# A change to a kernel

A Trainium2 kernel in raw Bass for eight cores. Each change is traced through the code before it is run; then its result is given, and at the end why.

## The inputs

From the reference program:

~~~python
kernel_name = 'mk_sandwich_d1_jaxref_4096_957ae6'
~~~

The reference program's inputs, by name, type and shape, before any split over the cores:

~~~text
L0_attn_u: float32 [4, 4096, 4096]
L0_attn_Lambda_ri: float32 [64, 2]
L0_attn_p_ri: float32 [64, 2]
L0_attn_q_ri: float32 [64, 2]
L0_attn_Vc_ri: float32 [64, 64, 2]
L0_attn_Ct_ri: float32 [1, 64, 2]
L0_attn_Bp: float32 [64, 1]
L0_attn_D: float32 [1]
L0_attn_log_step: float32 [1]
L0_ffn_gate_qweight: int32 [512, 11008]
L0_ffn_gate_scales: float32 [32, 11008]
L0_ffn_gate_qzeros: int32 [32, 1376]
L0_ffn_gate_g_idx: int32 [4096]
L0_ffn_up_qweight: int32 [512, 11008]
L0_ffn_up_scales: float32 [32, 11008]
L0_ffn_up_qzeros: int32 [32, 1376]
L0_ffn_up_g_idx: int32 [4096]
L0_ffn_down_qweight: int32 [1376, 4096]
L0_ffn_down_scales: float32 [86, 4096]
L0_ffn_down_qzeros: int32 [86, 512]
L0_ffn_down_g_idx: int32 [11008]
~~~

## The kernel

This version passes the check below. Parts that the changes do not touch are left out, as marked.

~~~python
import numpy as np
import ml_dtypes
import concourse.bass as bass
import concourse.mybir as mybir
from concourse.bass_utils import run_bass_kernel_spmd
F32 = mybir.dt.float32
BF16 = mybir.dt.bfloat16
U16 = mybir.dt.uint16
AF = mybir.ActivationFunctionType
ALU = mybir.AluOpType
P = 128
D = 4096
TOK = 2048
NT = TOK // P
INTER = 11008
NCH = INTER // P
EPS = 1e-5
NPL = 4
NG = 8
NBANK = 5
GB = [5, 6, 3, 4]
UB = [0, 1, 2, 7]
XSB = 7
NGRP = 22
RING = 4
NMG = 8
NKB = 11
TGW = 16384
UNITS = [(mg, kb) for mg in range(NMG) for kb in range(NKB)]
REM = [(0, 0), (2, 0), (0, 1), (2, 1), (1, 0), (1, 1)]
def inter_order():
    out = []
    for c in range(NCH):
        p = np.arange(P)
        if c < 80:
            kb, r = divmod(c, 8)
            s, h = divmod(r, 2)
            out.append(1024 * kb + 8 * p + 4 * h + s)
        else:
            third, nib = REM[c - 80]
            out.append(10240 + 2 * (128 * third + p) + nib)
    return np.concatenate(out)
def build_program():
    nc = bass.Bass("TRN2", target_bir_lowering=False)
    def dram_in(name, shape, dt):
        return nc.dram_tensor(name, list(shape), dt, kind="ExternalInput")
    x_h = dram_in("x", [TOK, D], F32)
    sp_h = dram_in("ssm", [P, 12], F32)
# ... lines 49 to 57 left out
    zq_h = {m: dram_in("zq" + m, [P, 736], U16) for m in "gu"}
    qd_h = dram_in("qwd", [NMG, NKB, P, 1024], U16)
    sd_h = dram_in("scd", [NCH, D], F32)
    zqd_h = dram_in("zqd", [P, 688], U16)
# ... lines 62 to 64 left out
    out_h = nc.dram_tensor("out", [TOK, D], F32, kind="ExternalOutput")
    x1_h = nc.dram_tensor("x1_scr", [TOK, D], F32, kind="Internal")
    kpad_h = nc.dram_tensor("kpad_scr", [4224], BF16, kind="Internal")
    zc_h = {m: nc.dram_tensor("zc_" + m, [NCH, D], U16, kind="Internal") for m in "gu"}
    zcd_h = nc.dram_tensor("zc_d", [NCH, D], U16, kind="Internal")
    hs_h = nc.dram_tensor("h_scr", [4, P, NCH, 512], BF16, kind="Internal")
    wd_h = nc.dram_tensor("wd_scr", [NMG, P, NCH, 512], BF16, kind="Internal")
    base = (nc.sbuf_base + 31) // 32 * 32
    top = nc.sbuf_top
    def sba(name, shape, dt, at):
        nbytes = int(np.prod(shape[1:])) * mybir.dt.size(dt)
        assert at % 32 == 0 and base + at + nbytes <= top, (name, at, nbytes)
        return nc.alloc_sbuf_tensor_at(name, list(shape), dt, offset=base + at)
    def run(start, end):
        cur = [start]
        def place(name, shape, dt):
            at = (cur[0] + 31) // 32 * 32
            cur[0] = at + int(np.prod(shape[1:])) * mybir.dt.size(dt)
            assert cur[0] <= end, (name, cur[0], end)
            return sba(name, shape, dt, at)
        return place
    XT = 3936
# ... lines 87 to 91 left out
    mv1, mv2, mv3, mv4 = (keep(f"mv{i}", [P, 2 * NT], F32) for i in (1, 2, 3, 4))
    nm1, nm2, nm3, nm4 = (keep(f"nm{i}", [P, NT], F32) for i in (1, 2, 3, 4))
# ... lines 94 to 98 left out
    st4 = [keep(f"st4_{i}", [P, 48], F32) for i in range(4)]
    xt = sba("xt", [P, 65536], BF16, XT)
    xps = xt[:].ap[0][0]
    def xt_ap(col, dims):
        return bass.AP(xt[:].tensor, xt[:].offset + col, [[xps, P]] + dims)
    def ubf(c):
        return xt[:, 3 * TGW + c * 512 + 256:3 * TGW + c * 512 + 384]
    def uT(c):
        return xt[:, 3 * TGW + c * 512 + 384:3 * TGW + c * 512 + 512]
    pa = run(XT, XT + 32768)
    tan = pa("tan_s", [P, 2048], F32)
    dd = pa("dd", [P, 2048], F32)
    den = pa("den", [P, 2048], F32)
    rr = pa("rr", [P, 2048], F32)
# ... lines 113 to 125 left out
    sig = pb("sig", [P, 1], F32)
    nsig = pb("nsig", [P, 1], F32)
    lam = pb("lam", [P, 2], F32)
    l2 = pb("l2", [P, 1], F32)
    sc1 = pb("sc1", [P, 1], F32)
# ... lines 131 to 165 left out
    hb = sba("hb", [P, NCH * 512], BF16, XT)
    orow = [sba(f"orow{i}", [P, D], F32, at) for i, at in
            enumerate([XT + 88064, XT + 104448, R0 + 8192, R0 + 24576])]
    xrow = [sba("xrow0", [P, D], F32, R0 + 40960), sba("xrow1", [P, D], F32, XT + 120832)]
    xlast = [sba(f"xlast{i}", [P, D], F32, XT + 16384 * i) for i in range(2)]
    ring = [sba(f"ring{i}", [P, 2048], BF16, R0 + 57344 + 4096 * i) for i in range(RING)]
    pbank = [nc.psum_tensor(f"pb{i}", [P, 512], F32).__enter__() for i in range(8)]
    def pbf(i):
        return pbank[i][:].bitcast(BF16)
    def colap(t, off, dims, rows=P):
        a = t[:]
        return bass.AP(a.tensor, a.offset + off, [[a.ap[0][0], rows]] + dims)
    def twice(t, n):
        return colap(t, 0, [[0, 2], [1, n]])
    sems = {}
    for nm in ["d_par", "d_tn0", "d_tn1", "d_tn2", "d_tn3", "d_tab", "d_id", "d_z", "d_zst", "d_kp", "d_t0", "d_t1", "d_t2", "d_t3",
               "d_x00", "d_x01", "d_x10", "d_x11", "d_x20", "d_x21",
               "d_x1s0", "d_x1s1",
               "d_g0", "d_g1", "d_u0", "d_u1", "d_wl", "d_h85", "d_wst", "d_hst",
               "d_hl0", "d_hl1", "d_hl2", "d_hl3",
               "d_r0", "d_r1", "d_r2", "d_r3", "d_xw0", "d_xw1", "d_xe0", "d_xe1",
               "p_a", "p_u", "p_conv", "p_xs", "p_g", "p_up", "p_d",
               "v_seq", "v_a", "v_dd", "v_vec", "v_rec", "v_z", "v_s1", "v_y", "v_s2", "v_x1", "v_s3",
               "v_wg", "v_wu", "v_wd", "v_h", "v_s4", "v_f",
               "a_seq", "a_a", "a_s1", "a_un", "a_uT", "a_r2", "a_nbx", "a_x1n", "a_xt",
               "a_silu", "a_ev", "a_f"]:
        sems[nm] = nc.alloc_semaphore(name=nm)
    for q in range(NGRP):
        sems[f"d_h{q}"] = nc.alloc_semaphore(name=f"d_h{q}")
    for tt in range(4):
        for q in range(4):
            sems[f"d_o{tt}_{q}"] = nc.alloc_semaphore(name=f"d_o{tt}_{q}")
    S = type("S", (), sems)
    d_x = [[S.d_x00, S.d_x01], [S.d_x10, S.d_x11], [S.d_x20, S.d_x21]]
    d_tn = [S.d_tn0, S.d_tn1, S.d_tn2, S.d_tn3]
    d_t = [S.d_t0, S.d_t1, S.d_t2, S.d_t3]
    d_x1s = [S.d_x1s0, S.d_x1s1]
    d_w = {"g": [S.d_g0, S.d_g1], "u": [S.d_u0, S.d_u1]}
    d_hl = [S.d_hl0, S.d_hl1, S.d_hl2, S.d_hl3]
    d_r = [S.d_r0, S.d_r1, S.d_r2, S.d_r3]
    d_xw = [S.d_xw0, S.d_xw1]
    d_xe = [S.d_xe0, S.d_xe1]
    d_o = [[sems[f"d_o{tt}_{q}"] for q in range(4)] for tt in range(4)]
    d_h = [sems[f"d_h{q}"] for q in range(NGRP)]
    v_w = {"g": S.v_wg, "u": S.v_wu}
    p_c = {"g": S.p_g, "u": S.p_up}
    seen = {}
    def W(eng, tag, sem, val):
        if val <= 0 or seen.get((tag, sem.name), 0) >= val:
            return
        seen[(tag, sem.name)] = val
        eng.wait_ge(sem, val)
    def n_g(t, g):
        return NG * t + NG - g
    def tg_outer(m, i):
        return (m == "g" and i == 0) or (m == "u" and i == NCH - 1)
    def n_plane(m, i, s):
        if s == NPL - 1:
            return 7 * i + 7
        return 7 * i + (4 + s if tg_outer(m, i) else 1 + s)
    def n_bank(m, i, tg):
        if tg_outer(m, i) and tg < 3:
            return 7 * i + tg + 1
        return 7 * i + 4 + tg
    def n_wgrp(M, q):
        return 25 * M + (25 if q == NGRP - 1 else q + 1)
    def n_obank(M, tt):
        return 25 * M + 22 + tt
    def extra(i):
        return 1 <= i <= 6
    def units_by(i):
        return min(len(UNITS), i + 1 + min(i, 6))
    blk = nc.Block().__enter__()
    @blk.sync
    def _(sy):
# ... lines 241 to 252 left out
        def load_x(t):
            for h in range(2):
                sy.dma_start(out=xb[t % 3][:, 2048 * h:2048 * h + 2048],
                             in_=bass.AP(x_h, t * P * D + 2048 * h, [[D, P], [1, 2048]])
                             ).then_inc(d_x[t % 3][h], 16)
# ... lines 258 to 271 left out
        def store_x1(t, h):
            sy.wait_ge(S.v_x1, 4 * t + 2 * h + 2)
            sy.dma_start(out=bass.AP(x1_h, t * P * D + 2048 * h, [[D, P], [1, 2048]]),
                         in_=xb[t % 3][:, 2048 * h:2048 * h + 2048]
                         ).then_inc(d_x1s[h], 16)
        def load_w(m, i):
            W(sy, "sy", v_w[m], NPL * (i - 1))
            ds = d_w[m][i % 2]
            sy.dma_start(out=qw[m][i % 2][:],
                         in_=bass.AP(qw_h[m], i * P * 1024, [[1024, P], [1, 1024]])
                         ).then_inc(ds, 16)
            sy.dma_start(out=sc[m][i % 2][:],
                         in_=bass.AP(sc_h[m], i * D, [[512, 8], [0, 16], [1, 512]])
                         ).then_inc(ds, 16)
            sy.dma_start(out=zz[m][i % 2][:],
                         in_=bass.AP(zc_h[m], i * D, [[512, 8], [0, 16], [1, 512]])
                         ).then_inc(ds, 16)
# ... lines 289 to 294 left out
        for m_ in range(NT):
            store_x1(m_, 0)
            store_x1(m_, 1)
            if m_ + 3 < NT:
                for h in range(2):
                    sy.wait_ge(d_x1s[h], 16 * (m_ + 1))
                sy.wait_ge(S.a_x1n, 4 * m_ + 4)
                load_x(m_ + 3)
            if m_ == NT - 3:
                sy.wait_ge(S.d_zst, 48)
                for h in range(2):
                    sy.wait_ge(d_x1s[h], 16 * (m_ + 1))
                sy.wait_ge(S.a_x1n, 4 * m_ + 4)
                load_w("g", 0)
            if m_ == NT - 2:
                for h in range(2):
                    sy.wait_ge(d_x1s[h], 16 * (m_ + 1))
                sy.wait_ge(S.a_x1n, 4 * m_ + 4)
                load_w("u", 0)
        for h in range(2):
            sy.wait_ge(d_x1s[h], 16 * NT)
        sy.wait_ge(S.a_x1n, 4 * NT)
        def load_unit(u):
            mg, kb = UNITS[u]
# ... lines 319 to 338 left out
        def store_unit(u):
            mg, kb = UNITS[u]
            n = 8 if kb < 10 else 6
            sy.wait_ge(S.v_wd, NPL * (u + 1))
            sy.dma_start(out=bass.AP(wd_h, mg * P * NCH * 512 + 8 * kb * 512,
                                     [[NCH * 512, P], [1, 512 * n]]),
                         in_=wdo[:, 0:512 * n]).then_inc(S.d_wst, 16)
        def store_h(i):
            sy.wait_ge(S.v_h, 4 * i + 4)
            sy.dma_start(out=bass.AP(hs_h, 512 * i, [[NCH * 512, P], [P * NCH * 512, 4], [1, 512]]),
                         in_=hT[:].rearrange("p (a b) -> p a b", a=4)).then_inc(S.d_hst, 16)
        def load_ring(n):
            M, q = divmod(n, NGRP)
            if n >= RING:
                W(sy, "sy", S.p_d, n_wgrp((n - RING) // NGRP, (n - RING) % NGRP))
            wide = min(4, NCH - 4 * q) * 512
            sy.dma_start(out=ring[n % RING][:, 0:wide],
                         in_=bass.AP(wd_h, (M % NMG) * P * NCH * 512 + q * 2048,
                                     [[NCH * 512, P], [1, wide]])
                         ).then_inc(d_r[n % RING], 16)
        def load_h(b, q):
            wide = min(4, NCH - 4 * q) * 512
            sy.dma_start(out=hb[:, q * 2048:q * 2048 + wide],
                         in_=bass.AP(hs_h, b * P * NCH * 512 + q * 2048,
                                     [[NCH * 512, P], [1, wide]])
                         ).then_inc(d_h[q], 16)
# ... lines 365 to 389 left out
        for tg in range(4):
            sy.wait_ge(S.v_h, 4 * (NCH - 1) + tg + 1)
            sy.dma_start(out=bass.AP(hs_h, tg * P * NCH * 512 + 512 * (NCH - 1),
                                     [[NCH * 512, P], [1, 512]]),
                         in_=hT[:, 512 * tg:512 * tg + 512]).then_inc(d_hl[tg], 16)
        nh = 0
        for n in range(RING, 4 * NMG * NGRP):
            load_ring(n)
            if n == NGRP - 2:
                for tg in range(4):
                    sy.wait_ge(d_hl[tg], 16)
                sy.dma_start(out=hb[:, 512 * (NCH - 1):512 * NCH],
                             in_=bass.AP(hs_h, 512 * (NCH - 1), [[NCH * 512, P], [1, 512]])
                             ).then_inc(S.d_h85, 16)
            b, k = divmod(n - RING + NGRP, NMG * NGRP)
            if 1 <= b <= 3 and k <= 2 * NGRP:
                while nh < min(NGRP * b, NGRP * (b - 1) + 4 * (k + 1) // 5):
                    load_h(b, nh % NGRP)
                    nh += 1
    @blk.gpsimd
    def _(g):
        for h in range(2):
            g.wait_ge(d_x1s[h], 16 * NT)
        g.wait_ge(S.p_up, 7 * NCH)
        g.wait_ge(S.v_h, 4 * NCH)
        g.wait_ge(S.d_wst, 16 * len(UNITS))
        def load_xrow(j, q):
            g.dma_start(out=xrow[j % 2][:, 1024 * q:1024 * q + 1024],
                        in_=bass.AP(x1_h, j * P * D + 1024 * q, [[D, P], [1, 1024]])
                        ).then_inc(d_xw[j % 2], 16)
        def store_out(j, q):
            g.wait_ge(S.v_f, 2 * j + q // 2 + 1)
            g.dma_start(out=bass.AP(out_h, j * P * D + 1024 * q, [[D, P], [1, 1024]]),
                        in_=orow[j % 4][:, 1024 * q:1024 * q + 1024]
                        ).then_inc(d_o[j % 4][q], 16)
        for tt in range(2):
            for q in range(4):
                g.wait_ge(S.p_d, n_wgrp(1, 8 * tt + 2 * q + 1))
                load_xrow(tt, q)
        for b in range(3):
            for tt in range(2):
                g.wait_ge(S.v_f, 2 * (4 * b + tt) + 2)
                for q in range(4):
                    g.wait_ge(S.p_d, n_wgrp(NMG * (b + 1), 8 * tt + 2 * q + 1))
                    load_xrow(4 * b + tt + 2, q)
                    if q == 3:
                        store_out(4 * b + tt, 0)
            for q in range(4):
                for tt in range(2 if q == 0 else 0, 4):
                    if q > 0:
                        g.wait_ge(S.p_d, n_wgrp(NMG * (b + 1) + q, 3 + 4 * tt))
                    store_out(4 * b + tt, q)
            for tt in range(2):
                for q in range(4):
                    g.wait_ge(S.p_d, n_wgrp(NMG * (b + 1) + 4, 8 * tt + 2 * q + 1))
                    load_xrow(4 * b + 4 + tt, q)
        for k in range(2):
            for q in range(4):
                g.wait_ge(S.p_d, n_wgrp(4 * NMG - 1, 3 + 4 * k + q))
                g.dma_start(out=xlast[k][:, 1024 * q:1024 * q + 1024],
                            in_=bass.AP(x1_h, (14 + k) * P * D + 1024 * q, [[D, P], [1, 1024]])
                            ).then_inc(d_xe[k], 16)
        for tt in range(4):
            for q in range(4):
                store_out(12 + tt, q)
        for tt in range(4):
            for q in range(4):
                g.wait_ge(d_o[tt][q], 64)
    @blk.scalar
    def _(sc_):
        seq = 0
        for p in range(4):
            sc_.dma_start(out=tan[64:128, 512 * p:512 * p + 512],
                          in_=bass.AP(tan_h, 2048 + 512 * p, [[0, 64], [1, 512]])
                          ).then_inc(d_tn[p], 16)
        sc_.wait_ge(S.d_par, 48)
        sc_.activation(out=step[:], in_=ssm[:, 10:11], func=AF.Exp).then_inc(S.a_a, 1)
        for p in range(4):
            sc_.wait_ge(S.v_dd, p + 1)
            sc_.activation(out=den[:, 512 * p:512 * p + 512], in_=dd[:, 512 * p:512 * p + 512],
                           func=AF.Square).then_inc(S.a_a, 1)
        def norm_u(t):
            nonlocal seq
            sc_.wait_ge(S.v_s1, t + 1)
            sc_.activation(out=r1[:, t:t + 1], in_=mv1[:, 2 * t + 1:2 * t + 2], func=AF.Ln,
                           bias=eps_t[:, 0:1]).then_inc(S.a_seq, 1)
            seq += 1
            sc_.wait_ge(S.a_seq, seq)
            sc_.activation(out=r1[:, t:t + 1], in_=r1[:, t:t + 1], func=AF.Exp,
                           scale=-0.5).then_inc(S.a_seq, 1)
            seq += 1
            sc_.wait_ge(S.a_seq, seq)
            sc_.mul(b1[:, t:t + 1], nm1[:, t:t + 1], r1[:, t:t + 1]).then_inc(S.a_seq, 1)
            seq += 1
            sc_.mul(s1[:, t:t + 1], ssm[:, 11:12], r1[:, t:t + 1]).then_inc(S.a_s1, 1)
            sc_.wait_ge(S.a_seq, seq)
            W(sc_, "a", S.p_u, NG * t)
            for h in (1, 0):
                sc_.activation(out=xt_ap(3 * TGW + 383 + 8192 * h, [[512, 16], [-1, 128]]),
                               in_=xb[t % 3][:, 2048 * h:2048 * h + 2048].rearrange(
                                   "p (a b) -> p a b", a=16),
                               func=AF.Identity, scale=r1[:, t:t + 1],
                               bias=b1[:, t:t + 1]).then_inc(S.a_un, 1)
        def copy_u(t, g):
            W(sc_, "a", S.p_u, n_g(t, g))
            if t > 0:
                W(sc_, "a", S.p_conv, n_g(t - 1, g))
            sc_.activation(out=xt_ap(3 * TGW + 4 * g * 512 + 384, [[512, 4], [1, 128]]),
                           in_=pbf(5 + g % 2)[:, 0:512].rearrange("p (a b) -> p a b", a=4),
                           func=AF.Identity).then_inc(S.a_uT, 1)
        def copy_x(t, s):
            sc_.wait_ge(S.p_xs, 4 * t + s + 1)
            W(sc_, "a", S.d_zst, 48)
            if t == NT - 2:
                W(sc_, "a", S.p_u, NG * NT)
            if t == NT - 1:
                W(sc_, "a", S.p_conv, NG * NT)
            sc_.activation(out=xt_ap((t // 4) * TGW + s * 512 + (t % 4) * 128,
                                     [[2048, 8], [1, 128]]),
                           in_=pbf(XSB).rearrange("p (a b) -> p a b", a=8),
                           func=AF.Identity).then_inc(S.a_xt, 1)
        def scale_y(t):
            nonlocal seq
            sc_.wait_ge(S.v_s2, t + 1)
            sc_.activation(out=r2[:, t:t + 1], in_=mv2[:, 2 * t + 1:2 * t + 2], func=AF.Ln,
                           bias=eps_t[:, 0:1]).then_inc(S.a_seq, 1)
            seq += 1
            sc_.wait_ge(S.a_seq, seq)
            sc_.activation(out=r2[:, t:t + 1], in_=r2[:, t:t + 1], func=AF.Exp,
                           scale=-0.5).then_inc(S.a_r2, 1)
            sc_.wait_ge(S.a_r2, t + 1)
            sc_.mul(nbx[:, t:t + 1], nm2[:, t:t + 1], r2[:, t:t + 1]).then_inc(S.a_nbx, 1)
        def norm_x1(t):
            nonlocal seq
            sc_.wait_ge(S.v_s3, t + 1)
            sc_.activation(out=r3[:, t:t + 1], in_=mv3[:, 2 * t + 1:2 * t + 2], func=AF.Ln,
                           bias=eps_t[:, 0:1]).then_inc(S.a_seq, 1)
            seq += 1
            sc_.wait_ge(S.a_seq, seq)
            sc_.activation(out=r3[:, t:t + 1], in_=r3[:, t:t + 1], func=AF.Exp,
                           scale=-0.5).then_inc(S.a_seq, 1)
            seq += 1
            sc_.wait_ge(S.a_seq, seq)
            sc_.mul(b3[:, t:t + 1], nm3[:, t:t + 1], r3[:, t:t + 1]).then_inc(S.a_seq, 1)
            seq += 1
            sc_.wait_ge(S.a_seq, seq)
        def part_x1(t, q):
            W(sc_, "a", S.p_xs, 4 * t + q - 1)
            sc_.activation(out=x1n[q % 2][:], in_=xb[t % 3][:, 1024 * q:1024 * q + 1024],
                           func=AF.Identity, scale=r3[:, t:t + 1],
                           bias=b3[:, t:t + 1]).then_inc(S.a_x1n, 1)
        norm_u(0)
        for g in range(NG - 1, -1, -1):
# ... lines 543 to 569 left out
            if t >= 1:
                copy_x(t - 1, 2)
            if more:
                copy_u(t + 1, 1)
            if t >= 1:
                copy_x(t - 1, 3)
            if more:
                copy_u(t + 1, 0)
        for i in range(NCH):
            for tg in range(4):
                sc_.wait_ge(S.p_g, n_bank("g", i, tg))
                W(sc_, "a", S.v_h, 4 * (i - 1) + tg + 1)
                sc_.activation(out=silu[tg][:], in_=pbank[GB[tg]][:],
                               func=AF.Silu).then_inc(S.a_silu, 1)
        for b in range(4):
            for mg in range(NMG):
                M = b * NMG + mg
                banks = GB if M % 2 == 0 else UB
                for tt in range(4):
                    sc_.wait_ge(S.p_d, n_obank(M, tt))
                    if M == 0:
                        W(sc_, "a", S.p_up, 7 * NCH)
                        for tg in range(4):
                            W(sc_, "a", d_hl[tg], 16)
                    if mg % 2 == 0:
                        W(sc_, "a", d_o[tt][mg // 2], 16 * b)
                    sc_.activation(out=orow[tt][:, 512 * mg:512 * mg + 512],
                                   in_=pbank[banks[tt]][:],
                                   func=AF.Identity).then_inc(S.a_ev, 1)
            for tt in range(4):
                j = 4 * b + tt
                sc_.wait_ge(S.v_s4, j + 1)
                sc_.activation(out=r4[:, j:j + 1], in_=mv4[:, 2 * j + 1:2 * j + 2], func=AF.Ln,
                               bias=eps_t[:, 0:1]).then_inc(S.a_seq, 1)
                seq += 1
                sc_.wait_ge(S.a_seq, seq)
                sc_.activation(out=r4[:, j:j + 1], in_=r4[:, j:j + 1], func=AF.Exp,
                               scale=-0.5).then_inc(S.a_seq, 1)
                seq += 1
                sc_.wait_ge(S.a_seq, seq)
                W(sc_, "a", S.a_nbx, j + 1)
                sc_.activation(out=c4[:, j:j + 1], in_=nm4[:, j:j + 1], func=AF.Identity,
                               scale=r4[:, j:j + 1], bias=nbx[:, j:j + 1]).then_inc(S.a_seq, 1)
                seq += 1
                sc_.wait_ge(S.a_seq, seq)
                for h in range(2):
                    half = orow[tt][:, 2048 * h:2048 * h + 2048]
                    sc_.activation(out=half, in_=half, func=AF.Identity,
                                   scale=r4[:, j:j + 1], bias=c4[:, j:j + 1]).then_inc(S.a_f, 1)
    @blk.vector
    def _(v):
        seq = 0
        def self_tick(inst):
            nonlocal seq
            inst.then_inc(S.v_seq, 1)
            seq += 1
        self_tick(v.memset(eps_t[:], EPS))
        self_tick(v.memset(vr2[:], 0.0))
        self_tick(v.memset(vd2[:], 0.0))
        v.wait_ge(S.a_a, 1)
        self_tick(v.tensor_scalar(out=sig[:], in0=step[:], scalar1=0.5, scalar2=None, op0=ALU.mult))
        self_tick(v.tensor_scalar(out=nsig[:], in0=step[:], scalar1=-0.5, scalar2=None, op0=ALU.mult))
        v.wait_ge(S.v_seq, seq)
        v.tensor_scalar(out=lam[:], in0=ssm[:, 0:2], scalar1=sig[:, 0:1], scalar2=None,
                        op0=ALU.mult).then_inc(S.v_a, 1)
        v.wait_ge(S.v_a, 1)
        for p in range(4):
            v.wait_ge(d_tn[p], 32)
            v.tensor_scalar(out=dd[:, 512 * p:512 * p + 512], in0=tan[:, 512 * p:512 * p + 512],
                            scalar1=lam[:, 1:2], scalar2=None,
                            op0=ALU.subtract).then_inc(S.v_dd, 1)
        self_tick(v.tensor_tensor(out=l2[:], in0=lam[:, 0:1], in1=lam[:, 0:1], op=ALU.mult))
        self_tick(v.tensor_tensor(out=sc1[:], in0=lam[:, 0:1], in1=nsig[:], op=ALU.mult))
        v.wait_ge(S.p_a, 1)
        self_tick(v.tensor_copy(out=ssm[:, 6:8], in_=pbank[1][:, 0:2]))
        l_re = colap(ssm, 2, [[2, 2], [0, 2]])
        l_im = colap(ssm, 3, [[2, 2], [0, 2]])
        q_re = colap(ssm, 6, [[0, 2], [2, 2]])
        q_im = colap(ssm, 7, [[0, 2], [2, 2]])
        v.wait_ge(S.v_seq, seq)
        def p22(i):
            return colap(pr4[i], 0, [[2, 2], [1, 2]])
        self_tick(v.tensor_tensor(out=p22(0), in0=l_re, in1=q_re, op=ALU.mult))
        self_tick(v.tensor_tensor(out=p22(1), in0=l_im, in1=q_im, op=ALU.mult))
        self_tick(v.tensor_tensor(out=p22(2), in0=l_re, in1=q_im, op=ALU.mult))
        self_tick(v.tensor_tensor(out=p22(3), in0=l_im, in1=q_re, op=ALU.mult))
        v.wait_ge(S.v_seq, seq)
        v_re = colap(vab, 0, [[2, 4]])
        v_im = colap(vab, 1, [[2, 4]])
        self_tick(v.tensor_tensor(out=v_re, in0=pr4[0][:], in1=pr4[1][:], op=ALU.add))
        self_tick(v.tensor_tensor(out=v_im, in0=pr4[2][:], in1=pr4[3][:], op=ALU.subtract))
        v.wait_ge(S.v_seq, seq)
        for h in range(2):
            lo, hi = 64 * h, 64 * h + 64
            self_tick(v.tensor_scalar(out=vr2[lo:hi, 8 * h:8 * h + 8], in0=vab[lo:hi, :],
                                      scalar1=sc1[lo:hi, 0:1], scalar2=None, op0=ALU.mult))
            self_tick(v.tensor_scalar(out=vd2[lo:hi, 8 * h:8 * h + 8:2], in0=vab[lo:hi, 1:8:2],
                                      scalar1=sig[lo:hi, 0:1], scalar2=None, op0=ALU.mult))
            v.tensor_scalar(out=vd2[lo:hi, 8 * h + 1:8 * h + 8:2], in0=vab[lo:hi, 0:8:2],
                            scalar1=nsig[lo:hi, 0:1], scalar2=None,
                            op0=ALU.mult).then_inc(S.v_vec, 1)
        def stats_x(t):
            for h in range(2):
                v.wait_ge(d_x[t % 3][h], 16 * (t // 3 + 1))
                for k in range(4 * h, 4 * h + 4):
                    self_tick(v.bn_stats(out=st1[t % 2][:, 6 * k:6 * k + 6],
                                         in_=xb[t % 3][:, 512 * k:512 * k + 512]))
            v.wait_ge(S.v_seq, seq)
            self_tick(v.bn_aggr(out=mv1[:, 2 * t:2 * t + 2], in_=st1[t % 2][:]))
            v.wait_ge(S.v_seq, seq)
            v.tensor_scalar(out=nm1[:, t:t + 1], in0=mv1[:, 2 * t:2 * t + 1], scalar1=-1.0,
                            scalar2=None, op0=ALU.mult).then_inc(S.v_s1, 1)
        for p in range(4):
            cut = slice(512 * p, 512 * p + 512)
            v.wait_ge(S.a_a, 2 + p)
            self_tick(v.tensor_scalar(out=den[:, cut], in0=den[:, cut], scalar1=l2[:, 0:1],
                                      scalar2=None, op0=ALU.add))
            v.wait_ge(S.v_seq, seq)
            self_tick(v.reciprocal(out=rr[:, cut], in_=den[:, cut]))
            v.wait_ge(S.v_seq, seq)
            v.tensor_tensor(out=dr[:, cut], in0=dd[:, cut], in1=rr[:, cut],
                            op=ALU.mult).then_inc(S.v_rec, 1)
        stats_x(0)
        v.wait_ge(S.p_a, 2)
        self_tick(v.tensor_copy(out=kk[:], in_=pbank[0][:, 0:256]))
        def kc(k):
            return colap(kk, k, [[8, 32]])
        tq = tab128[:, 0:32]
        v.wait_ge(S.d_tab, 32)
        v.wait_ge(S.v_seq, seq)
        self_tick(v.tensor_scalar(out=w1[:], in0=kc(6), scalar1=1.0, scalar2=None, op0=ALU.add))
        self_tick(v.tensor_tensor(out=ta[1][:], in0=kc(7), in1=kc(7), op=ALU.mult))
        self_tick(v.tensor_tensor(out=ta[2][:], in0=kc(2), in1=kc(4), op=ALU.mult))
        self_tick(v.tensor_tensor(out=ta[3][:], in0=kc(3), in1=kc(5), op=ALU.mult))
        self_tick(v.tensor_tensor(out=ta[4][:], in0=kc(2), in1=kc(5), op=ALU.mult))
        self_tick(v.tensor_tensor(out=ta[5][:], in0=kc(3), in1=kc(4), op=ALU.mult))
        v.wait_ge(S.v_seq, seq)
        self_tick(v.tensor_tensor(out=ta[0][:], in0=w1[:], in1=w1[:], op=ALU.mult))
        self_tick(v.tensor_tensor(out=ta[6][:], in0=ta[2][:], in1=ta[3][:], op=ALU.subtract))
        self_tick(v.tensor_tensor(out=ta[7][:], in0=ta[4][:], in1=ta[5][:], op=ALU.add))
        v.wait_ge(S.v_seq, seq)
        self_tick(v.tensor_tensor(out=nn[:], in0=ta[0][:], in1=ta[1][:], op=ALU.add))
        self_tick(v.tensor_tensor(out=ta[2][:], in0=ta[6][:], in1=w1[:], op=ALU.mult))
        self_tick(v.tensor_tensor(out=ta[3][:], in0=ta[7][:], in1=kc(7), op=ALU.mult))
        self_tick(v.tensor_tensor(out=ta[4][:], in0=ta[7][:], in1=w1[:], op=ALU.mult))
        self_tick(v.tensor_tensor(out=ta[5][:], in0=ta[6][:], in1=kc(7), op=ALU.mult))
        v.wait_ge(S.v_seq, seq)
        self_tick(v.reciprocal(out=rn[:], in_=nn[:]))
        self_tick(v.tensor_tensor(out=ta[0][:], in0=ta[2][:], in1=ta[3][:], op=ALU.add))
        self_tick(v.tensor_tensor(out=ta[1][:], in0=ta[4][:], in1=ta[5][:], op=ALU.subtract))
        v.wait_ge(S.v_seq, seq)
# ... lines 721 to 729 left out
        v.tensor_tensor(out=aa[0][:], in0=kr[:], in1=ta[4][:], op=ALU.subtract).then_inc(S.v_a, 1)
        v.tensor_tensor(out=aa[1][:], in0=ki[:], in1=ta[5][:], op=ALU.add).then_inc(S.v_a, 1)
        v.wait_ge(S.p_a, 3)
        self_tick(v.tensor_tensor(out=m12[:, 0:256], in0=pbank[2][0:32, 0:256],
                                  in1=tab32[:, 96:352], op=ALU.mult))
        v.tensor_tensor(out=m12[:, 256:512], in0=pbank[2][0:32, 0:256],
                        in1=tab32[:, 352:608], op=ALU.mult).then_inc(S.v_a, 1)
        v.wait_ge(S.p_a, 4)
        v.tensor_copy(out=ktb[:], in_=pbank[3][0:32, 0:P]).then_inc(S.v_a, 1)
        def unpack_z():
            v.wait_ge(S.d_z, 48)
            for m in "gu":
# ... lines 742 to 757 left out
                v.tensor_scalar(out=zu[m][:], in0=zu[m][:], scalar1=1, scalar2=None,
                                op0=ALU.add).then_inc(S.v_z, 1)
            for s in range(4):
                self_tick(v.tensor_scalar(
# ... lines 762 to 764 left out
            v.tensor_scalar(out=zud[:], in0=zud[:], scalar1=1, scalar2=None,
                            op0=ALU.add).then_inc(S.v_z, 1)
        def stats_y(t):
            v.wait_ge(S.v_seq, seq)
            self_tick(v.bn_aggr(out=mv2[:, 2 * t:2 * t + 2], in_=st2[t % 2][:]))
            v.wait_ge(S.v_seq, seq)
            v.tensor_scalar(out=nm2[:, t:t + 1], in0=mv2[:, 2 * t:2 * t + 1], scalar1=-1.0,
                            scalar2=None, op0=ALU.mult).then_inc(S.v_s2, 1)
        def make_x1(t):
            v.wait_ge(S.a_r2, t + 1)
            W(v, "v", S.a_un, 2 * t + 2)
            for q in range(4):
                cut = xb[t % 3][:, 1024 * q:1024 * q + 1024]
                v.scalar_tensor_tensor(out=cut, in0=yb[:, 1024 * q:1024 * q + 1024],
                                       scalar=r2[:, t:t + 1], in1=cut,
                                       op0=ALU.mult, op1=ALU.add).then_inc(S.v_x1, 1)
                v.wait_ge(S.v_x1, 4 * t + q + 1)
                for k in (2 * q, 2 * q + 1):
# ... lines 783 to 787 left out
            v.tensor_scalar(out=nm3[:, t:t + 1], in0=mv3[:, 2 * t:2 * t + 1], scalar1=-1.0,
                            scalar2=None, op0=ALU.mult).then_inc(S.v_s3, 1)
        def take_y(t):
            v.wait_ge(S.a_s1, t + 1)
            for g in range(NG - 1, -1, -1):
                n = n_g(t, g)
                cut = yb[:, 512 * g:512 * g + 512]
                v.wait_ge(S.p_conv, n)
                v.scalar_tensor_tensor(out=cut, in0=xb[t % 3][:, 512 * g:512 * g + 512],
                                       scalar=s1[:, t:t + 1],
                                       in1=pbank[(n - 1) % NBANK][:],
                                       op0=ALU.mult, op1=ALU.add).then_inc(S.v_y, 1)
                v.wait_ge(S.v_y, n)
                self_tick(v.bn_stats(out=st2[t % 2][:, 6 * g:6 * g + 6], in_=cut))
        def pair(t, at=0):
            return t[:, at:at + 1024].rearrange("p (a b) -> p a b", a=2)
        def unpack(out, src, s):
            self_tick(v.tensor_scalar(out=out, in0=src, scalar1=4 * s, scalar2=15,
                                      op0=ALU.logical_shift_right, op1=ALU.bitwise_and))
# ... lines 807 to 825 left out
        def deq_unit(u):
            mg, kb = UNITS[u]
            w, w16 = wdo, wdo.bitcast(U16)
            v.wait_ge(S.d_wl, sum(48 if UNITS[x][1] < 10 else 112 for x in range(u + 1)))
            W(v, "v", S.d_wst, 16 * u)
            if kb < 10:
                for s0 in (0, 2):
# ... lines 833 to 838 left out
                    for s in (s0, s0 + 1):
                        v.wait_ge(S.v_seq, seq - 1 + s - s0)
                        v.tensor_tensor(out=pair(w, 1024 * s), in0=pair(w, 1024 * s),
                                        in1=twice(sd, 512), op=ALU.mult).then_inc(S.v_wd, 1)
                return
            for s in (0, 1):
# ... lines 845 to 857 left out
            for s in (0, 1):
                v.tensor_tensor(out=w[:, 1024 * s:1024 * s + 1024],
                                in0=w[:, 1024 * s:1024 * s + 1024],
                                in1=sd[:, 0:1024], op=ALU.mult).then_inc(S.v_wd, 1)
            for s in (2, 3):
                v.tensor_tensor(out=w[:, 512 * s + 1024:512 * s + 1536],
                                in0=w[:, 512 * s + 1024:512 * s + 1536],
                                in1=sd[:, 1024:1536], op=ALU.mult).then_inc(S.v_wd, 1)
        def make_h(i):
            if i > 0:
                v.wait_ge(S.d_hst, 16 * i)
            for tg in range(4):
                v.wait_ge(S.a_silu, 4 * i + tg + 1)
                v.wait_ge(S.p_up, n_bank("u", i, tg))
                v.tensor_tensor(out=hT[:, 512 * tg:512 * tg + 512], in0=silu[tg][:],
                                in1=pbank[UB[tg]][:], op=ALU.mult).then_inc(S.v_h, 1)
        for t in range(NT + 1):
            if t >= 1:
# ... lines 876 to 883 left out
                deq("g", 0)
            if t < NT:
                take_y(t)
        deq("u", 0)
        done = 0
        for i in range(NCH):
            if i > 0:
                deq("g", i)
                make_h(i - 1)
                deq("u", i)
            for u in range(done, units_by(i)):
                deq_unit(u)
            done = units_by(i)
        make_h(NCH - 1)
        for b in range(4):
            for mg in range(NMG):
                M = b * NMG + mg
                for tt in range(4):
                    v.wait_ge(S.a_ev, 4 * M + tt + 1)
                    self_tick(v.bn_stats(out=st4[tt][:, 6 * mg:6 * mg + 6],
                                         in_=orow[tt][:, 512 * mg:512 * mg + 512]))
            for tt in range(4):
                j = 4 * b + tt
                v.wait_ge(S.v_seq, seq)
                self_tick(v.bn_aggr(out=mv4[:, 2 * j:2 * j + 2], in_=st4[tt][:]))
                v.wait_ge(S.v_seq, seq)
                v.tensor_scalar(out=nm4[:, j:j + 1], in0=mv4[:, 2 * j:2 * j + 1], scalar1=-1.0,
                                scalar2=None, op0=ALU.mult).then_inc(S.v_s4, 1)
            for tt in range(4):
                j = 4 * b + tt
                if j < 14:
                    row = xrow[j % 2]
                    v.wait_ge(d_xw[j % 2], 64 * (j // 2 + 1))
                else:
                    row = xlast[j - 14]
                    v.wait_ge(d_xe[j - 14], 64)
                for h in range(2):
                    half = orow[tt][:, 2048 * h:2048 * h + 2048]
                    v.wait_ge(S.a_f, 2 * j + h + 1)
                    v.tensor_tensor(out=half, in0=half,
                                    in1=row[:, 2048 * h:2048 * h + 2048],
                                    op=ALU.add).then_inc(S.v_f, 1)
    @blk.tensor
    def _(te):
        te.wait_ge(S.d_par, 48)
        te.matmul(pbank[1][:, 0:1], vct[:, 0:P], bp[:], start=True, stop=True)
        te.matmul(pbank[1][:, 1:2], vct[:, P:2 * P], bp[:], start=True,
                  stop=True).then_inc(S.p_a, 1)
        te.wait_ge(S.v_vec, 2)
        for p in range(4):
            te.wait_ge(S.v_rec, p + 1)
            for l0 in range(4 * p, 4 * p + 4):
                o = pbank[0][:, 16 * l0:16 * l0 + 16]
                te.matmul(o, rr[:, P * l0:P * l0 + P], vr2[:], start=True, stop=False)
                inst = te.matmul(o, dr[:, P * l0:P * l0 + P], vd2[:], start=False, stop=True)
        inst.then_inc(S.p_a, 1)
        te.wait_ge(S.d_tab, 32)
        te.wait_ge(S.v_a, 3)
        te.matmul(pbank[2][0:32, 0:256], aa[0][:], tab128[:, 32:288], start=True, stop=False)
        te.matmul(pbank[2][0:32, 0:256], aa[1][:], tab128[:, 288:544], start=False,
                  stop=True).then_inc(S.p_a, 1)
        te.wait_ge(S.v_a, 4)
        for k, gk in enumerate((0, 1, 2, 2)):
            inst = te.matmul(pbank[3][0:32, 0:P], tab32[:, 32 * gk:32 * gk + 32],
                             m12[:, P * k:P * k + P], start=(k == 0), stop=(k == 3))
        inst.then_inc(S.p_a, 1)
        te.wait_ge(S.d_id, 16)
        def turn_u(t, g):
            W(te, "p", S.a_un, 2 * t + (1 if g >= 4 else 2))
            W(te, "p", S.a_uT, n_g(t, g) - 2)
            for k in range(4):
                inst = te.transpose(pbf(5 + g % 2)[:, P * k:P * k + P], ubf(4 * g + k), ident[:])
            inst.then_inc(S.p_u, 1)
        def turn_x(t, s):
            W(te, "p", S.a_x1n, 4 * t + s + 1)
            W(te, "p", S.a_xt, 4 * t + s)
            for k in range(8):
                at = 4 * (k % 2) + k // 2
                inst = te.transpose(pbf(XSB)[:, P * k:P * k + P],
                                    x1n[s % 2][:, at:at + 1017:8], ident[:])
            inst.then_inc(S.p_xs, 1)
        def conv(t, g):
            n = n_g(t, g)
            bank = pbank[(n - 1) % NBANK]
            W(te, "p", S.v_y, n - NBANK)
            for c in range(4 * g - 1, -1, -1):
                W(te, "p", S.a_uT, n_g(t, c // 4))
                for k in range((4 * g - c + 3) // 8 + 1):
                    W(te, "p", d_t[k], 16)
                te.matmul(bank[:], uT(c), toep[:, P * (4 * g - c):P * (4 * g - c) + 512],
                          start=(c == 4 * g - 1), stop=False)
            for k in range(4):
                W(te, "p", S.a_uT, n_g(t, g))
                inst = te.matmul(bank[:, P * k:512], uT(4 * g + k), toep[:, 0:512 - P * k],
                                 start=(g == 0 and k == 0), stop=(k == 3))
# ... lines 979 to 1005 left out
        def mm(m, i, s, c, tg):
            bank = pbank[(GB if m == "g" else UB)[tg]]
            return te.matmul(bank[:], wt[m][:, P * c:P * c + P],
                             xt[:, TGW * tg + 512 * c:TGW * tg + 512 * c + 512],
                             start=(c == 0), stop=(c == 31))
        def product(m, i):
            free, gone = (S.a_silu, 4 * (i - 1)) if m == "g" else (S.v_h, 4 * (i - 1))
            for c in range(32):
                W(te, "p", v_w[m], NPL * i + c // 8 + 1)
                for tg in range(4):
                    if c == 0 and i > 0:
                        W(te, "p", free, gone + tg + 1)
                    inst = mm(m, i, c // 8, c, tg)
                    if c == 31 or (c % 8 == 7 and tg == 3):
                        inst.then_inc(p_c[m], 1)
        def product_by_bank(m, i, tg):
            if i > 0:
                W(te, "p", S.a_silu if m == "g" else S.v_h, 4 * (i - 1) + tg + 1)
            for c in range(32):
                W(te, "p", v_w[m], NPL * i + c // 8 + 1)
                inst = mm(m, i, c // 8, c, tg)
                if c == 31 or (c % 8 == 7 and tg == 3):
                    inst.then_inc(p_c[m], 1)
        te.wait_ge(S.v_y, NG * NT)
        for tg in range(3):
            te.wait_ge(S.a_xt, 16 * tg + 16)
            product_by_bank("g", 0, tg)
        for s in range(4):
            turn_x(NT - 1, s)
        te.wait_ge(S.a_xt, 64)
        product_by_bank("g", 0, 3)
        product("u", 0)
# ... lines 1038 to 1044 left out
        for b in range(4):
            for mg in range(NMG):
                M = b * NMG + mg
                banks = GB if M % 2 == 0 else UB
                for q in range(NGRP):
# ... lines 1050 to 1055 left out
                    for c in cs:
                        here = hT if M == 0 and c == NCH - 1 else hb
                        at = 0 if M == 0 and c == NCH - 1 else 512 * c
                        if here is hT:
                            te.wait_ge(S.v_h, 4 * (NCH - 1) + 1)
                        for tt in range(4):
                            if c == 0:
# ... lines 1063 to 1073 left out
                            if c == NCH - 1 or (c == cs[-1] and tt == 3):
                                inst.then_inc(S.p_d, 1)
                    n += 1
    blk.__exit__(None, None, None)
# ... lines 1078 to 1084 left out
        half = np.pi * ell / 4096
        half = np.where(ell == 2048, np.float64(np.float32(np.pi)) / 2, half)
# ... lines 1087 to 1101 left out
_NC_CACHE = {}
def layout_gate(qweight, scales, qzeros, order):
    q = np.ascontiguousarray(qweight[:, order]).view(np.uint16)
    q = q.reshape(4, P, NCH, P, 2).transpose(2, 1, 4, 0, 3)
    s = scales[:, order].reshape(4, 8, NCH, P).transpose(2, 1, 0, 3)
    main = np.ascontiguousarray(qzeros[:, 0:1280]).view(np.uint16)
    main = main.reshape(4, 8, 10, 4, 32, 2).transpose(1, 0, 3, 2, 5, 4).reshape(P, 20, 32)
    tail = np.ascontiguousarray(qzeros[:, 1280:1376]).view(np.uint8)
    tail = tail.reshape(4, 8, 3, 4, 32).transpose(1, 0, 3, 2, 4).reshape(P, 3, 32)
    tail = tail[:, [0, 2, 1], :].astype(np.uint16)
    z = np.concatenate([main, tail], axis=1)
    return (np.ascontiguousarray(q).reshape(NCH, P, 1024),
            np.ascontiguousarray(s).reshape(NCH, D), np.ascontiguousarray(z).reshape(P, 736))
def layout_down(qweight, qzeros):
    main = np.ascontiguousarray(qweight[0:1280]).view(np.uint16)
    main = main.reshape(10, P, NMG, 512, 2).transpose(2, 0, 1, 4, 3)
    tail = np.ascontiguousarray(qweight[1280:1376]).view(np.uint8).reshape(96, D, 4)
    tail = np.ascontiguousarray(tail.transpose(0, 2, 1)).reshape(3, P, NMG, 512)
    low = np.ascontiguousarray(np.stack([tail[0], tail[1]], axis=-1)).view(np.uint16)[..., 0]
    high = tail[2].astype(np.uint16)
    tail = np.stack([low, high], axis=2).transpose(1, 0, 2, 3)[:, None]
    q = np.concatenate([main, tail], axis=1)
    z = np.ascontiguousarray(qzeros).view(np.uint16)
    return np.ascontiguousarray(q).reshape(NMG, NKB, P, 1024), z.reshape(P, 688)
# ... lines 1126 to 1132 left out
    def arr(name, dt, shape):
        return np.ascontiguousarray(np.asarray(inputs[name]).reshape(shape), dt)
    lam = arr("L0_attn_Lambda_ri", np.float32, (64, 2))
# ... lines 1136 to 1167 left out
~~~

## The check

Each version is built for the chip and then run in the instruction-level simulator with its race detector on. The run must end, and the outputs must be finite and agree with the reference within bounds. A version can fail by a data race, a semaphore race, a deadlock, NaN or inf, wrong values, a read of memory that it has not written, or a refusal by the build. The simulator fills memory that was never written with NaN and refuses most reads of bytes that still belong to an earlier tile. The race detector takes semaphore waits and drains, with what follows from them, as order. Queue order serves between TensorE's matmuls and transposes, except in the row-tile case below; on another engine it does not order a compute instruction's write after an earlier compute instruction's read, whatever the distance. It also counts as data races, when nothing orders them, two engines on one PSUM bank and 32-partition quadrant, reads included; two matmuls from different row tiles of one tiling mode into one bank and quadrant; and two Pool instructions in which different Q7 cores both read or both write the same 16 partitions, the cores being counted from each operand's start partition. A wait on an engine's compute instruction covers its earlier compute instructions. Most reads of SBUF or PSUM bytes last written under another tensor's name are refused, padding included.

## Change 1, to the kernel above

~~~diff
--- before.py
+++ after.py
@@ -187,7 +187,7 @@
                "p_a", "p_u", "p_conv", "p_xs", "p_g", "p_up", "p_d",
                "v_seq", "v_a", "v_dd", "v_vec", "v_rec", "v_z", "v_s1", "v_y", "v_s2", "v_x1", "v_s3",
                "v_wg", "v_wu", "v_wd", "v_h", "v_s4", "v_f",
-               "a_seq", "a_a", "a_s1", "a_un", "a_uT", "a_r2", "a_nbx", "a_x1n", "a_xt",
+               "a_seq", "a_a", "a_s1", "a_un", "a_r0", "v_l2", "a_uT", "a_r2", "a_nbx", "a_x1n", "a_xt",
                "a_silu", "a_ev", "a_f"]:
         sems[nm] = nc.alloc_semaphore(name=nm)
     for q in range(NGRP):
@@ -418,7 +418,7 @@
                         in_=bass.AP(x1_h, j * P * D + 1024 * q, [[D, P], [1, 1024]])
                         ).then_inc(d_xw[j % 2], 16)
         def store_out(j, q):
-            g.wait_ge(S.v_f, 2 * j + q // 2 + 1)
+            g.wait_ge(S.v_f, 4 * j + q + 1)
             g.dma_start(out=bass.AP(out_h, j * P * D + 1024 * q, [[D, P], [1, 1024]]),
                         in_=orow[j % 4][:, 1024 * q:1024 * q + 1024]
                         ).then_inc(d_o[j % 4][q], 16)
@@ -428,7 +428,7 @@
                 load_xrow(tt, q)
         for b in range(3):
             for tt in range(2):
-                g.wait_ge(S.v_f, 2 * (4 * b + tt) + 2)
+                g.wait_ge(S.v_f, 4 * (4 * b + tt) + 4)
                 for q in range(4):
                     g.wait_ge(S.p_d, n_wgrp(NMG * (b + 1), 8 * tt + 2 * q + 1))
                     load_xrow(4 * b + tt + 2, q)
@@ -466,8 +466,17 @@
         sc_.activation(out=step[:], in_=ssm[:, 10:11], func=AF.Exp).then_inc(S.a_a, 1)
         for p in range(4):
             sc_.wait_ge(S.v_dd, p + 1)
-            sc_.activation(out=den[:, 512 * p:512 * p + 512], in_=dd[:, 512 * p:512 * p + 512],
-                           func=AF.Square).then_inc(S.a_a, 1)
+            cut = slice(512 * p, 512 * p + 512)
+            sc_.activation(out=den[:, cut], in_=dd[:, cut], func=AF.Square).then_inc(S.a_a, 1)
+            if p == 0:
+                sc_.wait_ge(S.v_l2, 1)
+            sc_.wait_ge(S.a_a, 2 + p)
+            sc_.activation(out=rr[:, cut], in_=den[:, cut], func=AF.Ln,
+                           bias=l2[:, 0:1]).then_inc(S.a_seq, 1)
+            seq += 1
+            sc_.wait_ge(S.a_seq, seq)
+            sc_.activation(out=rr[:, cut], in_=rr[:, cut], func=AF.Exp,
+                           scale=-1.0).then_inc(S.a_r0, 1)
         def norm_u(t):
             nonlocal seq
             sc_.wait_ge(S.v_s1, t + 1)
@@ -612,9 +621,9 @@
                                scale=r4[:, j:j + 1], bias=nbx[:, j:j + 1]).then_inc(S.a_seq, 1)
                 seq += 1
                 sc_.wait_ge(S.a_seq, seq)
-                for h in range(2):
-                    half = orow[tt][:, 2048 * h:2048 * h + 2048]
-                    sc_.activation(out=half, in_=half, func=AF.Identity,
+                for q in range(4):
+                    part = orow[tt][:, 1024 * q:1024 * q + 1024]
+                    sc_.activation(out=part, in_=part, func=AF.Identity,
                                    scale=r4[:, j:j + 1], bias=c4[:, j:j + 1]).then_inc(S.a_f, 1)
     @blk.vector
     def _(v):
@@ -633,13 +642,14 @@
         v.tensor_scalar(out=lam[:], in0=ssm[:, 0:2], scalar1=sig[:, 0:1], scalar2=None,
                         op0=ALU.mult).then_inc(S.v_a, 1)
         v.wait_ge(S.v_a, 1)
+        v.tensor_tensor(out=l2[:], in0=lam[:, 0:1], in1=lam[:, 0:1],
+                        op=ALU.mult).then_inc(S.v_l2, 1)
         for p in range(4):
             v.wait_ge(d_tn[p], 32)
             v.tensor_scalar(out=dd[:, 512 * p:512 * p + 512], in0=tan[:, 512 * p:512 * p + 512],
                             scalar1=lam[:, 1:2], scalar2=None,
                             op0=ALU.subtract).then_inc(S.v_dd, 1)
-        self_tick(v.tensor_tensor(out=l2[:], in0=lam[:, 0:1], in1=lam[:, 0:1], op=ALU.mult))
-        self_tick(v.tensor_tensor(out=sc1[:], in0=lam[:, 0:1], in1=nsig[:], op=ALU.mult))
+        self_tick(v.tensor_tensor(out=sc1[:], in0=lam[:, 0:1], in1=sig[:], op=ALU.mult))
         v.wait_ge(S.p_a, 1)
         self_tick(v.tensor_copy(out=ssm[:, 6:8], in_=pbank[1][:, 0:2]))
         l_re = colap(ssm, 2, [[2, 2], [0, 2]])
@@ -664,9 +674,9 @@
             self_tick(v.tensor_scalar(out=vr2[lo:hi, 8 * h:8 * h + 8], in0=vab[lo:hi, :],
                                       scalar1=sc1[lo:hi, 0:1], scalar2=None, op0=ALU.mult))
             self_tick(v.tensor_scalar(out=vd2[lo:hi, 8 * h:8 * h + 8:2], in0=vab[lo:hi, 1:8:2],
-                                      scalar1=sig[lo:hi, 0:1], scalar2=None, op0=ALU.mult))
+                                      scalar1=nsig[lo:hi, 0:1], scalar2=None, op0=ALU.mult))
             v.tensor_scalar(out=vd2[lo:hi, 8 * h + 1:8 * h + 8:2], in0=vab[lo:hi, 0:8:2],
-                            scalar1=nsig[lo:hi, 0:1], scalar2=None,
+                            scalar1=sig[lo:hi, 0:1], scalar2=None,
                             op0=ALU.mult).then_inc(S.v_vec, 1)
         def stats_x(t):
             for h in range(2):
@@ -681,11 +691,14 @@
                             scalar2=None, op0=ALU.mult).then_inc(S.v_s1, 1)
         for p in range(4):
             cut = slice(512 * p, 512 * p + 512)
-            v.wait_ge(S.a_a, 2 + p)
-            self_tick(v.tensor_scalar(out=den[:, cut], in0=den[:, cut], scalar1=l2[:, 0:1],
-                                      scalar2=None, op0=ALU.add))
+            v.wait_ge(S.a_r0, p + 1)
+            v.wait_ge(S.v_l2, 1)
+            self_tick(v.scalar_tensor_tensor(out=den[:, cut], in0=den[:, cut],
+                                             scalar=l2[:, 0:1], in1=rr[:, cut],
+                                             op0=ALU.add, op1=ALU.mult))
             v.wait_ge(S.v_seq, seq)
-            self_tick(v.reciprocal(out=rr[:, cut], in_=den[:, cut]))
+            self_tick(v.scalar_tensor_tensor(out=rr[:, cut], in0=den[:, cut], scalar=-2.0,
+                                             in1=rr[:, cut], op0=ALU.add, op1=ALU.mult))
             v.wait_ge(S.v_seq, seq)
             v.tensor_tensor(out=dr[:, cut], in0=dd[:, cut], in1=rr[:, cut],
                             op=ALU.mult).then_inc(S.v_rec, 1)
@@ -899,9 +912,13 @@
             for mg in range(NMG):
                 M = b * NMG + mg
                 for tt in range(4):
-                    v.wait_ge(S.a_ev, 4 * M + tt + 1)
-                    self_tick(v.bn_stats(out=st4[tt][:, 6 * mg:6 * mg + 6],
-                                         in_=orow[tt][:, 512 * mg:512 * mg + 512]))
+                    if M < 4 * NMG - 1:
+                        v.wait_ge(S.a_ev, 4 * M + tt + 1)
+                        part = orow[tt][:, 512 * mg:512 * mg + 512]
+                    else:
+                        v.wait_ge(S.p_d, n_obank(M, tt))
+                        part = pbank[UB[tt]][:]
+                    self_tick(v.bn_stats(out=st4[tt][:, 6 * mg:6 * mg + 6], in_=part))
             for tt in range(4):
                 j = 4 * b + tt
                 v.wait_ge(S.v_seq, seq)
@@ -917,11 +934,10 @@
                 else:
                     row = xlast[j - 14]
                     v.wait_ge(d_xe[j - 14], 64)
-                for h in range(2):
-                    half = orow[tt][:, 2048 * h:2048 * h + 2048]
-                    v.wait_ge(S.a_f, 2 * j + h + 1)
-                    v.tensor_tensor(out=half, in0=half,
-                                    in1=row[:, 2048 * h:2048 * h + 2048],
+                for q in range(4):
+                    part = orow[tt][:, 1024 * q:1024 * q + 1024]
+                    v.wait_ge(S.a_f, 4 * j + q + 1)
+                    v.tensor_tensor(out=part, in0=part, in1=row[:, 1024 * q:1024 * q + 1024],
                                     op=ALU.add).then_inc(S.v_f, 1)
     @blk.tensor
     def _(te):
~~~

### Trace

1. Hunks in order.
- Semaphore list: adds `a_r0` and `v_l2`.
- `store_out`: waits `v_f >= 4*j + q + 1`, formerly `2*j + q//2 + 1`. The `xrow` reload guard waits `4*(4*b+tt) + 4`.
- ScalarE prologue: after each Square into `den`, an Ln (bias `l2`) and an Exp (scale -1) into `rr`, with `a_seq` and `a_r0`.
- ScalarE epilogue: the normalisation of `orow` goes from two halves to four quarters, each incrementing `a_f`.
- VectorE prologue: `l2` moves ahead of `dd` and signals `v_l2`; `sc1` uses `sig`; the two `vd2` scalars swap `sig` and `nsig`.
- VectorE `rr` loop: add and reciprocal become two `scalar_tensor_tensor` instructions.
- VectorE final statistics: for `M = 31`, `bn_stats` reads `pbank[UB[tt]]` after a `p_d` wait, in place of `orow` after `a_ev`.
- VectorE final add: four quarters, each on `a_f >= 4*j + q + 1`.

2. Semaphores. The list gains two names. The printed list has under a hundred names, with 22 `d_h` and 16 `d_o` beside it, so the total stays well below the 256 that the Trainium skill gives per NeuronCore. Each name is unique and reaches `S` through `sems`.

3. The `v_f` count. VectorE now increments four times per row `j`, so quarter `q` of row `j` brings the value to `4j + q + 1`. `store_out(0, 0)` waits 1, `store_out(7, 2)` waits 31, `store_out(15, 3)` waits 64; the producer ends at 16*4 = 64. The reload guard for row `4b+tt` waits for all four quarters: row 0 gives 4, row 9 gives 40. That frees `xrow[j % 2]` after its last read. The store of quarter `q` reads columns 1024q to 1024q+1023, exactly the quarter added. These counts agree.

4. The `a_f` count. ScalarE gives four increments per row, and VectorE waits `4*j + q + 1`: row 0 needs 1 to 4, row 7 needs 29 to 32, row 15 needs 61 to 64. The cuts match on both engines.

5. ScalarE prologue, p = 0. Square increments `a_a` from 1 to 2. The next wait is `v_l2 >= 1`, then `a_a >= 2 + p = 2`, so Ln reads a completed `den`. Ln ticks `a_seq` to 1 and Exp waits for 1 before it rewrites `rr` in place. Exp increments `a_r0` to 1. At p = 3 the values are `a_a` 5, `a_seq` 4, `a_r0` 4. `norm_u` continues from the same `seq`, which is a local of the enclosing function, so its waits start at 5. No deadlock: `v_l2` is incremented before `dd` and depends only on `v_a >= 1`.

6. Is `l2` written before it is read, and on an order? `lam` is awaited through `v_a >= 1`; then `l2` is written with `v_l2`. ScalarE waits `v_l2`, and VectorE itself waits `v_l2` in the loop. The bias is a `[128,1]` fp32 operand, legal for ACTIVATE.

7. VectorE loop, p = 0. `a_r0 >= 1` covers Exp, and through ScalarE's `a_seq` wait also Ln's read of `den`, so VectorE's in-place write of `den` follows that read. The first instruction gives `(den + l2) * r0`; a `v_seq` wait follows; the second gives `(den*r0 - 2) * r0`, which is minus one Newton step, near `-1/den`. The `dr` product then waits `v_seq`. Its `v_rec` increment covers the earlier `rr` write, so the matmuls read settled `rr` and `dr`.

8. Does the sign cancel? `rr` and `dr` are both negated. `vr2` is `vab * sc1`, and `sc1` is now `lam*sig`, the negative of before. The even columns of `vd2` take `nsig`, the odd ones `sig`, both negated. Both matmuls therefore carry two sign flips and yield the same sums. The seed error is squared by the Newton step, so the accuracy of Ln and Exp is not a worry here. `sig` and `nsig` are covered by the `v_seq` wait preceding `lam`.

9. Last statistics hunk. For `M = 31`, `M % 2` is 1, so the TensorE banks are `UB = [0, 1, 2, 7]`, and VectorE reads the right banks. The `p_d` value `n_obank(31, tt)` is 25*31 + 22 + tt = 797 + tt, the same as ScalarE's. The matmuls into bank `UB[tt]` are complete at that value for both readers.

10. Removed wait: `a_ev >= 4*31 + tt + 1` no longer stands between ScalarE's eviction of column block 7 and `v_s4`. Can ScalarE's quarter q = 3 read `orow[tt]` before its own eviction lands? The Ln, Exp and `c4` instructions come later on ScalarE, and their `a_seq` waits cover the earlier evictions. This closes.

11. Who else touches `pbank[UB[tt]]` while VectorE reads it? ScalarE executes, for M = 31:
`sc_.wait_ge(S.p_d, n_obank(M, tt))`
then `sc_.activation(out=orow[tt][:, 512 * mg:...], in_=pbank[banks[tt]][:])`.
VectorE executes `v.wait_ge(S.p_d, n_obank(M, tt))` then `bn_stats(..., in_=pbank[UB[tt]][:])`. For tt = 0 both wait for 797 and both then read bank 0 over all 128 partitions.

12. Does any other wait order the two? VectorE's last `a_ev` wait is for M = 30, tt = 3, value 124; ScalarE's eviction of M = 31, tt = 0 makes 125, so it is not covered. ScalarE's other waits in that loop, under `M == 0` and on `d_o` for even `mg`, do not run here: `M` is 31 and `mg` is 7. ScalarE's next wait on VectorE is `v_s4 >= 13`, after all four evictions. Neither engine waits for the other, so the pair is unordered for tt = 0, 1, 2 and 3.

13. Both are reads; does that excuse them? No. The Trainium skill's PSUM page says two different engines on one bank and quadrant collide, ScalarE read with VectorE read included, and that colliding readers mostly get wrong data. The check counts reads too. The conflict is followed to failure.

14. Remaining places: for M < 31 the old `a_ev` path is kept. Hidden parts of `conv`, `deq`, `tables` and others are untouched by the diff and do not bear on this pair.

15. Weighing: the counts, signs and prologue ordering hold. The M = 31 reads of banks 0, 1, 2 and 7 by ScalarE and VectorE after the same `p_d` value are unordered on every schedule. The forecast is a PSUM bank conflict reported as a data race; nothing found earlier would stop the run first.

Verdict before the run: it fails with a data race (chance of passing: 4 in 100).

### Result

The version failed with a data race.

~~~text
PsumBankConflict: PSUM bank conflict (core 0): DVE READ(pb0) and the earlier Activation READ(pb0) both use PSUM bank 0, partitions 0-31, and nothing orders them: the earlier instruction is Activation instruction #1018 and engine DVE is only synchronized with Activation instructions through #1017.
Prior Instruction I-6000 : ACT Activation out=[dt.float32@orow0_151_set+3584:[[4096, 128], [1, 512]]] in=[dt.float32@pb0_set:[[512, 128], [1, 512]], 0, 1, 0] func=ActivationFunctionType.Identity  update:S[a_ev]++1
Current Instruction I-15058 : DVE BNStats out=[dt.float32@st4_0_69_set+42:[[48, 128], [1, 6]]] in=[dt.float32@pb0_set:[[512, 128], [1, 512]]]  update:S[v_seq]++1
~~~

## Trying a fix

Steps 11 to 13 found this: `pb0` is `UB[0]`, I-6000 is ScalarE's eviction, I-15058 the `bn_stats`. VectorE is synchronized only through #1017, before #1018. A repair can order each pair; making ScalarE wait keeps the early PSUM statistics.

~~~diff
--- before.py
+++ after.py
@@ -187,5 +187,5 @@
                "p_a", "p_u", "p_conv", "p_xs", "p_g", "p_up", "p_d",
                "v_seq", "v_a", "v_dd", "v_vec", "v_rec", "v_z", "v_s1", "v_y", "v_s2", "v_x1", "v_s3",
-               "v_wg", "v_wu", "v_wd", "v_h", "v_s4", "v_f",
+               "v_wg", "v_wu", "v_wd", "v_h", "v_s4", "v_f", "v_b4",
                "a_seq", "a_a", "a_s1", "a_un", "a_r0", "v_l2", "a_uT", "a_r2", "a_nbx", "a_x1n", "a_xt",
                "a_silu", "a_ev", "a_f"]:
@@ -597,4 +597,6 @@
                 for tt in range(4):
                     sc_.wait_ge(S.p_d, n_obank(M, tt))
+                    if M == 4 * NMG - 1:
+                        sc_.wait_ge(S.v_b4, tt + 1)
                     if M == 0:
                         W(sc_, "a", S.p_up, 7 * NCH)
@@ -915,12 +917,15 @@
                     if M < 4 * NMG - 1:
                         v.wait_ge(S.a_ev, 4 * M + tt + 1)
-                        part = orow[tt][:, 512 * mg:512 * mg + 512]
+                        self_tick(v.bn_stats(out=st4[tt][:, 6 * mg:6 * mg + 6],
+                                             in_=orow[tt][:, 512 * mg:512 * mg + 512]))
                     else:
                         v.wait_ge(S.p_d, n_obank(M, tt))
-                        part = pbank[UB[tt]][:]
-                    self_tick(v.bn_stats(out=st4[tt][:, 6 * mg:6 * mg + 6], in_=part))
+                        v.bn_stats(out=st4[tt][:, 6 * mg:6 * mg + 6],
+                                   in_=pbank[UB[tt]][:]).then_inc(S.v_b4, 1)
             for tt in range(4):
                 j = 4 * b + tt
                 v.wait_ge(S.v_seq, seq)
+                if b == 3:
+                    v.wait_ge(S.v_b4, tt + 1)
                 self_tick(v.bn_aggr(out=mv4[:, 2 * j:2 * j + 2], in_=st4[tt][:]))
                 v.wait_ge(S.v_seq, seq)
~~~

For `tt` 0 to 3, `v_b4` reaches `tt + 1` only after VectorE has read the bank, so ScalarE's read follows. Those statistics no longer tick `v_seq`; the new wait before `bn_aggr` covers them. VectorE needs only `p_d` and M = 30 evictions there, so no cycle arises. The total of `v_b4` is 4. A hidden later fault, such as wrong values, remains a small risk. Chance of passing: 91 in 100.

The patched version passed the check.

The run confirms that the added order clears the reported race and that no second fault follows in the check; the patched version was not run on a chip. The patch cures the fault for all four banks. It gives up the overlap of ScalarE's last four evictions with VectorE's statistics on the same banks, and keeps the direct PSUM reads. No other printed place needs the same mending.

## Why change 1 failed

The check's stated rule decides: two engines on one PSUM bank and 32-partition quadrant race unless something orders them, reads included. In the first kernel the `a_ev` wait put the last statistics after ScalarE's eviction, and they read `orow`, so VectorE touched no bank there.

A chip would be harmed when the reads overlap. The Trainium skill's PSUM page reports ScalarE-read with VectorE-read collisions giving error 1004 and mostly wrong data. This was not run on a chip.

The trace in hindsight. The forecast of the trace was right. Steps 11 to 13 decided it: a shared `p_d` wait, no other wait between the two engines, and reads counted.

In step 7, `(den*r0 - 2) * r0` and "near `-1/den`" are false, since both leave out `l2`. `den` held dd squared, and by then (dd squared + l2) * r0; the result approximates -1/(dd squared + l2).

The failing run names only the bank 0 pair. The pairs for tt = 1 to 3 (banks 1, 2 and 7) follow from the same lines, and no run tested them alone. The patched version leaves the prologue and the quarter counts of steps 3 to 8 as they are and passes, so the check found no fault in them.

To carry over. When a VectorE read moves from an evicted SBUF copy to the PSUM bank, check that it is ordered against ScalarE's eviction read: a shared wait on the matmul's semaphore orders each after the matmul, not one against the other.
